# Attention stage: key stacks stored as two zero-padded 128-row copies, with full-height score and probability matmuls

A Trainium2 kernel in raw Bass, reviewed for correctness before it was run.

## The reference

~~~python
import numpy as np
import jax
import jax.numpy as jnp
def _softmax(x, axis=-1):
    return jax.nn.softmax(x, axis=axis)
def _gelu(x):
    return jax.nn.gelu(x, approximate=True)
def _silu(x):
    return jax.nn.silu(x)
def _sigmoid(x):
    return jax.nn.sigmoid(x)
def _layernorm(x, axis=-1, eps=1e-05):
    m = jnp.mean(x, axis=axis, keepdims=True)
    v = jnp.var(x, axis=axis, keepdims=True)
    return (x - m) / jnp.sqrt(v + eps)
def _scatter_add(tgt, idx, src, axis=0):
    return tgt.at[idx].add(src)
def _segment_sum(src, seg, n):
    return jax.ops.segment_sum(src, seg, n)
kernel_name = 'mk_seq_preln_d2_jaxref_r8_f60ef3'
def setup_inputs(seed: int=0):
    np.random.seed(seed)
    _w = jnp.asarray
    def _L0_attn_setup():
        import jax, jax.numpy as jnp
        import numpy as np
        B, S, D, H = (2, 256, 128, 16)
        MASK_VAL = -50000.0
        key = jax.random.key(seed)
        k1, k2, k3, k4 = jax.random.split(key, 4)
        s = 1.0 / np.sqrt(D)
        return {'x': jax.random.normal(k1, (B, S, D), dtype=jnp.float32), 'Wq': jax.random.normal(k2, (D, D), dtype=jnp.float32) * s, 'Wkv': jax.random.normal(k3, (D, 2 * D), dtype=jnp.float32) * s, 'Wo': jax.random.normal(k4, (D, D), dtype=jnp.float32) * s}
    _L0_attn_in = _L0_attn_setup()
    def _L0_ffn_setup():
        import jax, jax.numpy as jnp
        import numpy as np
        B, S, D, H, E = (8, 256, 128, 512, 16)
        key = jax.random.key(seed)
        ks = jax.random.split(key, 4)
        sd = 1.0 / np.sqrt(D).astype(np.float32)
        sh = 1.0 / np.sqrt(H).astype(np.float32)
        return {'x': jax.random.normal(ks[0], (B, S, D), jnp.float32), 'Wg': jax.random.normal(ks[1], (D, E), jnp.float32) * sd, 'bg': jnp.zeros((E,), jnp.float32), 'W1': jax.random.normal(ks[2], (E, D, H), jnp.float32) * sd, 'b1': jnp.zeros((E, H), jnp.float32), 'W2': jax.random.normal(ks[3], (E, H, D), jnp.float32) * sh, 'b2': jnp.zeros((E, D), jnp.float32)}
    _L0_ffn_in = _L0_ffn_setup()
    def _L1_attn_setup():
        import jax, jax.numpy as jnp
        import numpy as np
        import math
        B, L, D_MODEL = (8, 256, 128)
        D_INNER, D_SSM = (256, 128)
        KEY_DIM, VALUE_DIM, H = (96, 192, 4)
        DK, DV = (KEY_DIM // H, VALUE_DIM // H)
        D_CONV = 4
        EPS = 1e-05
        def _dwconv(x, w, b):
            y = jax.lax.conv_general_dilated(x, w, window_strides=(1,), padding=[(1, 2)], dimension_numbers=('NCH', 'OIH', 'NCH'), feature_group_count=x.shape[1])
            return y + b[None, :, None]
        def _l2norm(x):
            return x * jax.lax.rsqrt(jnp.sum(x * x, axis=-1, keepdims=True) + 1e-06)
        def _gated_delta_rule(q, k, v, beta, gk):
            qT = jnp.moveaxis(q, 2, 0)
            kT = jnp.moveaxis(k, 2, 0)
            vT = jnp.moveaxis(v, 2, 0)
            bT = jnp.moveaxis(beta, 2, 0)
            gT = jnp.moveaxis(gk, 2, 0)
            S0 = jnp.zeros((q.shape[0], q.shape[1], q.shape[3], v.shape[3]), q.dtype)
            def step(S, inp):
                qt, kt, vt, bt, gt = inp
                S = S * jnp.exp(gt)[..., None, None]
                u = bt[..., None] * (vt - jnp.einsum('bhk,bhkv->bhv', kt, S))
                S = S + jnp.einsum('bhk,bhv->bhkv', kt, u)
                ot = jnp.einsum('bhk,bhkv->bhv', qt, S)
                return (S, ot)
            _, o = jax.lax.scan(step, S0, (qT, kT, vT, bT, gT))
            return jnp.moveaxis(o, 0, 2)
        key = jax.random.key(seed)
        ks = jax.random.split(key, 20)
        def w(k, shape, fan_in):
            return jax.random.normal(k, shape, jnp.float32) / np.sqrt(fan_in)
        dt = jnp.exp(jax.random.uniform(ks[14], (H,)) * (math.log(0.1) - math.log(0.001)) + math.log(0.001))
        dt = jnp.clip(dt, 0.0001)
        dt_bias = dt + jnp.log(-jnp.expm1(-dt))
        A = jax.random.uniform(ks[13], (H,), minval=0.5, maxval=16.0)
        return {'x': jax.random.normal(ks[0], (B, L, D_MODEL), jnp.float32), 'W_in': w(ks[1], (D_MODEL, D_INNER), D_MODEL), 'conv_x_w': w(ks[2], (D_SSM, 1, D_CONV), D_CONV), 'conv_x_b': jnp.zeros((D_SSM,), jnp.float32), 'conv_z_w': w(ks[3], (D_SSM, 1, D_CONV), D_CONV), 'conv_z_b': jnp.zeros((D_SSM,), jnp.float32), 'W_q': w(ks[4], (D_SSM, KEY_DIM), D_SSM), 'W_k': w(ks[5], (D_SSM, KEY_DIM), D_SSM), 'W_v': w(ks[6], (D_SSM, VALUE_DIM), D_SSM), 'W_g': w(ks[7], (D_SSM, VALUE_DIM), D_SSM), 'W_gk': w(ks[8], (D_SSM, H), D_SSM), 'W_b': w(ks[9], (D_SSM, H), D_SSM), 'b_b': jnp.zeros((H,), jnp.float32), 'A_log': jnp.log(A), 'dt_bias': dt_bias, 'g_norm_w': jnp.ones((DV,), jnp.float32), 'W_so': w(ks[10], (VALUE_DIM, D_SSM), VALUE_DIM), 'W_out': w(ks[11], (D_INNER, D_MODEL), D_INNER)}
    _L1_attn_in = _L1_attn_setup()
    def _L1_ffn_setup():
        import jax, jax.numpy as jnp
        import numpy as np
        DIM = 128
        def _reference_tuple_inner(x, W_r, W_k, W_v, mu_r, mu_k):
            B, T, C = x.shape
            x_prev = jnp.concatenate([jnp.zeros((B, 1, C), x.dtype), x[:, :-1, :]], axis=1)
            xr = mu_r * x + (1.0 - mu_r) * x_prev
            xk = mu_k * x + (1.0 - mu_k) * x_prev
            r = jax.nn.sigmoid(jnp.einsum('btc,dc->btd', xr, W_r))
            k = jnp.einsum('btc,dc->btd', xk, W_k)
            k_act = jnp.square(jax.nn.relu(k))
            out = r * jnp.einsum('btc,dc->btd', k_act, W_v)
            new_state = x[:, -1, :]
            return (out, new_state)
        key = jax.random.key(seed)
        ks = jax.random.split(key, 6)
        B, T, C = (8, 256, DIM)
        x = jax.random.normal(ks[0], (B, T, C), dtype=jnp.float32)
        s = 1.0 / np.sqrt(C)
        W_r = jax.random.uniform(ks[1], (C, C), jnp.float32, -s, s)
        W_k = jax.random.uniform(ks[2], (C, C), jnp.float32, -s, s)
        W_v = jax.random.uniform(ks[3], (C, C), jnp.float32, -s, s)
        mu_r = jax.random.uniform(ks[4], (C,), jnp.float32)
        mu_k = jax.random.uniform(ks[5], (C,), jnp.float32)
        return {'x': x, 'W_r': W_r, 'W_k': W_k, 'W_v': W_v, 'mu_r': mu_r, 'mu_k': mu_k}
    _L1_ffn_in = _L1_ffn_setup()
    _d = {'L0_attn_x': _L0_attn_in['x'], 'L0_attn_Wq': _L0_attn_in['Wq'], 'L0_attn_Wkv': _L0_attn_in['Wkv'], 'L0_attn_Wo': _L0_attn_in['Wo'], 'L0_ffn_Wg': _L0_ffn_in['Wg'], 'L0_ffn_bg': _L0_ffn_in['bg'], 'L0_ffn_W1': _L0_ffn_in['W1'], 'L0_ffn_b1': _L0_ffn_in['b1'], 'L0_ffn_W2': _L0_ffn_in['W2'], 'L0_ffn_b2': _L0_ffn_in['b2'], 'L1_attn_W_in': _L1_attn_in['W_in'], 'L1_attn_conv_x_w': _L1_attn_in['conv_x_w'], 'L1_attn_conv_x_b': _L1_attn_in['conv_x_b'], 'L1_attn_conv_z_w': _L1_attn_in['conv_z_w'], 'L1_attn_conv_z_b': _L1_attn_in['conv_z_b'], 'L1_attn_W_q': _L1_attn_in['W_q'], 'L1_attn_W_k': _L1_attn_in['W_k'], 'L1_attn_W_v': _L1_attn_in['W_v'], 'L1_attn_W_g': _L1_attn_in['W_g'], 'L1_attn_W_gk': _L1_attn_in['W_gk'], 'L1_attn_W_b': _L1_attn_in['W_b'], 'L1_attn_b_b': _L1_attn_in['b_b'], 'L1_attn_A_log': _L1_attn_in['A_log'], 'L1_attn_dt_bias': _L1_attn_in['dt_bias'], 'L1_attn_g_norm_w': _L1_attn_in['g_norm_w'], 'L1_attn_W_so': _L1_attn_in['W_so'], 'L1_attn_W_out': _L1_attn_in['W_out'], 'L1_ffn_W_r': _L1_ffn_in['W_r'], 'L1_ffn_W_k': _L1_ffn_in['W_k'], 'L1_ffn_W_v': _L1_ffn_in['W_v'], 'L1_ffn_mu_r': _L1_ffn_in['mu_r'], 'L1_ffn_mu_k': _L1_ffn_in['mu_k']}
    _x0 = _d['L0_attn_x']
    _d['L0_attn_x'] = jax.random.normal(jax.random.fold_in(jax.random.key(seed), 1), (2, 1024, 128), dtype=_x0.dtype)
    del _x0
    return _d
def reference(L0_attn_x, L0_attn_Wq, L0_attn_Wkv, L0_attn_Wo, L0_ffn_Wg, L0_ffn_bg, L0_ffn_W1, L0_ffn_b1, L0_ffn_W2, L0_ffn_b2, L1_attn_W_in, L1_attn_conv_x_w, L1_attn_conv_x_b, L1_attn_conv_z_w, L1_attn_conv_z_b, L1_attn_W_q, L1_attn_W_k, L1_attn_W_v, L1_attn_W_g, L1_attn_W_gk, L1_attn_W_b, L1_attn_b_b, L1_attn_A_log, L1_attn_dt_bias, L1_attn_g_norm_w, L1_attn_W_so, L1_attn_W_out, L1_ffn_W_r, L1_ffn_W_k, L1_ffn_W_v, L1_ffn_mu_r, L1_ffn_mu_k):
    def _L0_attn_ref(x, Wq, Wkv, Wo):
        import jax, jax.numpy as jnp
        import numpy as np
        B, S, D, H = (2, 256, 128, 16)
        MASK_VAL = -50000.0
        b, sl, d = x.shape
        h = H
        hd = d // h
        scale = hd ** (-0.5)
        q = x @ Wq
        kv = x @ Wkv
        k, v = jnp.split(kv, 2, axis=-1)
        q = q.reshape(b, sl, h, hd).transpose(0, 2, 1, 3)
        k = k.reshape(b, sl, h, hd).transpose(0, 2, 1, 3)
        v = v.reshape(b, sl, h, hd).transpose(0, 2, 1, 3)
        dots = jnp.einsum('bhid,bhjd->bhij', q * scale, k)
        causal = jnp.tril(jnp.ones((sl, sl), dtype=bool))
        dots = jnp.where(causal, dots, MASK_VAL)
        attn = jax.nn.softmax(dots, axis=-1)
        out = jnp.einsum('bhij,bhjd->bihd', attn, v).reshape(b, sl, d)
        return out @ Wo
    def _L0_ffn_ref(x, Wg, bg, W1, b1, W2, b2):
        import jax, jax.numpy as jnp
        import numpy as np
        B, S, D, H, E = (8, 256, 128, 512, 16)
        d = x.shape[-1]
        xf = x.reshape(-1, d)
        n_tok = xf.shape[0]
        n_exp = Wg.shape[1]
        cap = -(-n_tok // n_exp)
        score = jax.nn.softmax(xf @ Wg + bg, axis=-1)
        gate = jnp.max(score, axis=-1)
        idx = jnp.argmax(score, axis=-1)
        onehot = jax.nn.one_hot(idx, n_exp, dtype=jnp.int32)
        pos = jnp.sum((jnp.cumsum(onehot, axis=0) - 1) * onehot, axis=-1)
        keep = pos < cap
        safe_pos = jnp.where(keep, pos, cap - 1)
        buf = jnp.zeros((n_exp, cap, d), x.dtype).at[idx, safe_pos].add(jnp.where(keep[:, None], xf, 0.0))
        h = jax.nn.relu(jnp.einsum('ecd,edh->ech', buf, W1) + b1[:, None, :])
        y = jnp.einsum('ech,ehd->ecd', h, W2) + b2[:, None, :]
        out = y[idx, safe_pos] * gate[:, None]
        out = jnp.where(keep[:, None], out, 0.0)
        return out.reshape(x.shape)
    def _L1_attn_ref(x, W_in, conv_x_w, conv_x_b, conv_z_w, conv_z_b, W_q, W_k, W_v, W_g, W_gk, W_b, b_b, A_log, dt_bias, g_norm_w, W_so, W_out):
        import jax, jax.numpy as jnp
        import numpy as np
        import math
        B, L, D_MODEL = (8, 256, 128)
        D_INNER, D_SSM = (256, 128)
        KEY_DIM, VALUE_DIM, H = (96, 192, 4)
        DK, DV = (KEY_DIM // H, VALUE_DIM // H)
        D_CONV = 4
        EPS = 1e-05
        def _dwconv(x, w, b):
            y = jax.lax.conv_general_dilated(x, w, window_strides=(1,), padding=[(1, 2)], dimension_numbers=('NCH', 'OIH', 'NCH'), feature_group_count=x.shape[1])
            return y + b[None, :, None]
        def _l2norm(x):
            return x * jax.lax.rsqrt(jnp.sum(x * x, axis=-1, keepdims=True) + 1e-06)
        def _gated_delta_rule(q, k, v, beta, gk):
            qT = jnp.moveaxis(q, 2, 0)
            kT = jnp.moveaxis(k, 2, 0)
            vT = jnp.moveaxis(v, 2, 0)
            bT = jnp.moveaxis(beta, 2, 0)
            gT = jnp.moveaxis(gk, 2, 0)
            S0 = jnp.zeros((q.shape[0], q.shape[1], q.shape[3], v.shape[3]), q.dtype)
            def step(S, inp):
                qt, kt, vt, bt, gt = inp
                S = S * jnp.exp(gt)[..., None, None]
                u = bt[..., None] * (vt - jnp.einsum('bhk,bhkv->bhv', kt, S))
                S = S + jnp.einsum('bhk,bhv->bhkv', kt, u)
                ot = jnp.einsum('bhk,bhkv->bhv', qt, S)
                return (S, ot)
            _, o = jax.lax.scan(step, S0, (qT, kT, vT, bT, gT))
            return jnp.moveaxis(o, 0, 2)
        b, l, _ = x.shape
        xz = jnp.swapaxes(x @ W_in, 1, 2)
        xc, zc = jnp.split(xz, 2, axis=1)
        xs = jax.nn.silu(_dwconv(xc, conv_x_w, conv_x_b))
        zs = jax.nn.silu(_dwconv(zc, conv_z_w, conv_z_b))
        xs = jnp.swapaxes(xs, 1, 2)
        q = (xs @ W_q).reshape(b, l, H, DK).transpose(0, 2, 1, 3)
        k = (xs @ W_k).reshape(b, l, H, DK).transpose(0, 2, 1, 3)
        v = (xs @ W_v).reshape(b, l, H, DV).transpose(0, 2, 1, 3)
        gk = -jnp.exp(A_log) * jax.nn.softplus(xs @ W_gk + dt_bias)
        gk = jnp.swapaxes(gk, 1, 2)
        beta = jnp.swapaxes(jax.nn.sigmoid(xs @ W_b + b_b), 1, 2)
        q = _l2norm(q)
        k = _l2norm(k)
        o = _gated_delta_rule(q, k, v, beta, gk)
        o = o.transpose(0, 2, 1, 3)
        g = (xs @ W_g).reshape(b, l, H, DV)
        o = o * jax.lax.rsqrt(jnp.mean(o * o, axis=-1, keepdims=True) + EPS) * g_norm_w
        o = o * (g * jax.nn.sigmoid(g))
        o = o.reshape(b, l, VALUE_DIM)
        y = o @ W_so
        y = jnp.concatenate([y, jnp.swapaxes(zs, 1, 2)], axis=-1)
        return y @ W_out
    def _L1_ffn_ref(x, W_r, W_k, W_v, mu_r, mu_k):
        import jax, jax.numpy as jnp
        import numpy as np
        DIM = 128
        def _reference_tuple_inner(x, W_r, W_k, W_v, mu_r, mu_k):
            B, T, C = x.shape
            x_prev = jnp.concatenate([jnp.zeros((B, 1, C), x.dtype), x[:, :-1, :]], axis=1)
            xr = mu_r * x + (1.0 - mu_r) * x_prev
            xk = mu_k * x + (1.0 - mu_k) * x_prev
            r = jax.nn.sigmoid(jnp.einsum('btc,dc->btd', xr, W_r))
            k = jnp.einsum('btc,dc->btd', xk, W_k)
            k_act = jnp.square(jax.nn.relu(k))
            out = r * jnp.einsum('btc,dc->btd', k_act, W_v)
            new_state = x[:, -1, :]
            return (out, new_state)
        return _reference_tuple_inner(x, W_r, W_k, W_v, mu_r, mu_k)[0]
    x = L0_attn_x
    x = x + _L0_attn_ref(_layernorm(x, axis=-1), L0_attn_Wq, L0_attn_Wkv, L0_attn_Wo)
    x = x + _L0_ffn_ref(_layernorm(x, axis=-1), L0_ffn_Wg, L0_ffn_bg, L0_ffn_W1, L0_ffn_b1, L0_ffn_W2, L0_ffn_b2)
    x = x + _L1_attn_ref(_layernorm(x, axis=-1), L1_attn_W_in, L1_attn_conv_x_w, L1_attn_conv_x_b, L1_attn_conv_z_w, L1_attn_conv_z_b, L1_attn_W_q, L1_attn_W_k, L1_attn_W_v, L1_attn_W_g, L1_attn_W_gk, L1_attn_W_b, L1_attn_b_b, L1_attn_A_log, L1_attn_dt_bias, L1_attn_g_norm_w, L1_attn_W_so, L1_attn_W_out)
    x = x + _L1_ffn_ref(_layernorm(x, axis=-1), L1_ffn_W_r, L1_ffn_W_k, L1_ffn_W_v, L1_ffn_mu_r, L1_ffn_mu_k)
    return x
_drawn_inputs = setup_inputs
def setup_inputs(seed=0):
    import zlib
    import numpy as np
    out = dict(_drawn_inputs(seed))
    spreads = {'L0_ffn_bg': (0.0, 0.1),
     'L0_ffn_b1': (0.0, 0.423),
     'L0_ffn_b2': (0.0, 0.295),
     'L1_attn_conv_x_b': (0.0, 0.1),
     'L1_attn_conv_z_b': (0.0, 0.1),
     'L1_attn_b_b': (0.0, 2.0),
     'L1_attn_g_norm_w': (1.0, 0.2)}
    factors = {'L1_ffn_W_r': 3.43, 'L1_ffn_mu_r': 6.885}
    for name, (base, spread) in spreads.items():
        noise = np.random.default_rng([zlib.crc32(name.encode()), seed]).standard_normal(out[name].shape)
        drawn = base * np.exp(spread * noise) if base else spread * noise
        out[name] = jnp.asarray(drawn.astype(out[name].dtype))
    for name, factor in factors.items():
        out[name] = (out[name] * factor).astype(out[name].dtype)
    return out
~~~

## The kernel before

This version passed the check below.

Parts that the change does not touch are left out, as marked.

~~~python
from contextlib import ExitStack
import concourse.bass as bass
from concourse import mybir
F32 = mybir.dt.float32
BF16 = mybir.dt.bfloat16
I32 = mybir.dt.int32
U32 = mybir.dt.uint32
ALU = mybir.AluOpType
ACT = mybir.ActivationFunctionType
AX = mybir.AxisListType
P = 128
B, S, D = 2, 1024, 128
NT = B * S
NB = NT // P
BPB = S // P
EPS = 1e-5
H, HD = 16, 8
HG = 4
GR = H // HG
NU = B * GR
SCALE = HD ** -0.5
NPART = 3
Q_TERM = [0, 0, 0, 1, 1, 2]
K_TERM = [0, 1, 2, 0, 1, 0]
NTERM = len(Q_TERM)
KROWS = NTERM * HD
KROWS_M = KROWS + NPART
MASK_VAL = -50000.0
E, FF = 16, 512
CAP = -(-NT // E)
FC = FF // P
WSLOT = 4
CH = 32
NC = S // CH
GH, DK, DV = 4, 24, 48
def score_tiles():
    for a in range(HG // 2):
        for qb in range(BPB):
            n = (qb + 1) * P
            for k0 in range(0, n, 512):
                for j in range(2):
                    yield a, j, qb, k0, min(512, n - k0)
def prob_tiles():
    for c in range(S // 512):
        for kb in range(4 * c + 4):
            q0 = max(kb * P, c * 512)
            yield c, kb, q0, (c + 1) * 512 - q0
STILES = list(score_tiles())
PTILES = list(prob_tiles())
NS = len(STILES)
NPT = len(PTILES)
LEAD = 1536
# ... lines 53 to 58 left out
            done += 1
        counts.append(done)
        if n < 2 * NPT:
            want += 2 * PTILES[n // 2][3]
    return counts
SENT = score_schedule()
class Count:
    def __init__(self, eng, sem):
        self.eng, self.sem, self.n = eng, sem, 0
    def fence(self, ins):
        self.n += 1
        ins.then_inc(self.sem, 1)
        self.eng.wait_ge(self.sem, self.n)
def program(nc, t):
    ctx = ExitStack()
    with ctx:
        def sb(name, shape, dt, stack=ctx):
            return stack.enter_context(nc.sbuf_tensor(name, shape, dt))
        def sem(name):
            return ctx.enter_context(nc.semaphore(name))
        ps = ctx.enter_context(nc.psum_tensor("ps", [P, 8, 512], F32))
        def bank(i):
            return ps[:, i, :]
        X = sb("X", [P, NB, D], F32)
        XN = sb("XN", [P, NB, D], F32)
        XT = sb("XT", [P, NT], F32)
        bst = sb("bst", [P, NB, 6], F32)
        mv = sb("mv", [P, NB, 2], F32)
        ve = sb("ve", [P, NB], F32)
        rstd = sb("rstd", [P, NB], F32)
        neghalf = sb("neghalf", [P, 2 * NB * B], F32)
        ident = sb("ident", [P, P], F32)
        identb = sb("identb", [P, P], BF16)
        ones = sb("ones", [P, P], F32)
        x_tok = t["L0_attn_x"].rearrange("b (k p) d -> p (b k) d", p=P)
        out_tok = t["out"].rearrange("b (k p) d -> p (b k) d", p=P)
        ld_x = [sem(f"ld_x{i}") for i in range(4)]
        ld_w = sem("ld_w")
        cst = sem("cst")
        ln_var = sem("ln_var")
        ln_rstd = sem("ln_rstd")
        ln_xn = sem("ln_xn")
        ln_tr = sem("ln_tr")
        ln_xt = sem("ln_xt")
        s_dve, s_act, s_pool = sem("s_dve"), sem("s_act"), sem("s_pool")
        s_out = sem("s_out")
        def ln_stats(v, q):
            for j in range(4 * q, 4 * q + 4):
                i = nc.vector.bn_stats(bst[:, j, :], X[:, j, :])
            v.fence(i)
            for j in range(4 * q, 4 * q + 4):
                i = nc.vector.bn_aggr(mv[:, j, :], bst[:, j, :])
            v.fence(i)
            nc.vector.tensor_scalar(ve[:, 4 * q:4 * q + 4], mv[:, 4 * q:4 * q + 4, 1], EPS, None,
                                    ALU.add).then_inc(ln_var, 1)
        def ln_power(pool, k, q):
            pool.wait_ge(ln_var, 4 * k + q + 1)
            nc.gpsimd.tensor_tensor(rstd[:, 4 * q:4 * q + 4], ve[:, 4 * q:4 * q + 4],
                                    neghalf[:, 0:4], ALU.pow).then_inc(ln_rstd, 1)
        def ln_apply(dve, k, q):
            dve.wait_ge(ln_rstd, 4 * k + q + 1)
            if k and q == 0:
                dve.wait_ge(ln_tr, 4 * k)
            for j in range(4 * q, 4 * q + 4):
                i = nc.vector.tensor_scalar(XN[:, j, :], X[:, j, :], mv[:, j, 0:1], rstd[:, j:j + 1],
                                            ALU.subtract, ALU.mult)
            i.then_inc(ln_xn, 1)
        def ln_transpose(pe, k, q, b):
            pe.wait_ge(ln_xn, 4 * k + q + 1)
            for j in range(4):
                i = nc.tensor.transpose(bank(b)[:, j * P:(j + 1) * P], XN[:, 4 * q + j, :], ident[:, :])
            i.then_inc(ln_tr, 1)
        def ln_copy(act, k, q, b):
            act.wait_ge(ln_tr, 4 * k + q + 1)
            nc.scalar.activation(XT[:, 512 * q:512 * q + 512], bank(b), ACT.Copy).then_inc(ln_xt, 1)
        W1s = sb("W1s", [P, WSLOT, FF], F32)
        W2s = sb("W2s", [P, WSLOT, FC, D], F32)
        Wg = sb("Wg", [P, E], F32)
        bgr = sb("bgr", [1, E], F32)
        b2t = sb("b2t", [P, E, D], F32)
        b2r = b2t[0:1, :, :]
        b1row = sb("b1row", [E * FC, P], F32)
        zero = sb("zero", [P, D], F32)
        Wn = sb("Wn", [P, 3, D], F32)
        mu = sb("mu", [P, 2], F32)
        om = sb("om", [P, 2], F32)
        d_ld = sem("d_ld")
        places = nc.dram_tensor("places", [2 * NT, D], F32, kind="Internal").ap()
        answers = nc.dram_tensor("answers", [NT, D], F32, kind="Internal").ap()
        b_w = [sem(f"b_w{i}") for i in range(WSLOT)]
        b_cw = sem("b_cw")
        b_zero = sem("b_zero")
        b_fill = sem("b_fill")
        b_y = sem("b_y")
        def expert_weights(sp, e):
            if e >= WSLOT:
                sp.wait_ge(b_y, e - WSLOT + 1)
            s = e % WSLOT
            sp.dma_start(W1s[:, s, :], t["L0_ffn_W1"][e]).then_inc(b_w[s], 16)
            sp.dma_start(W2s[:, s, :, :], t["L0_ffn_W2"][e].rearrange("(c p) d -> p c d", p=P)).then_inc(b_w[s], 16)
        def expert_constants(sp):
            sp.wait_ge(b_zero, 1)
            sp.dma_start(places[0:NT, :].rearrange("(k p) d -> p k d", p=P),
                         zero[:, :].unsqueeze(1).to_broadcast([P, NB, D])).then_inc(b_fill, 16)
            sp.dma_start(Wg[:, :], t["L0_ffn_Wg"]).then_inc(b_cw, 16)
            sp.dma_start(bgr[:, :], t["L0_ffn_bg"].rearrange("(a e) -> a e", a=1)).then_inc(b_cw, 16)
            sp.dma_start(b2r[:, :, :], t["L0_ffn_b2"].rearrange("(a e) d -> a e d", a=1)).then_inc(b_cw, 16)
            sp.dma_start(b1row[:, :], t["L0_ffn_b1"].rearrange("e (c p) -> (e c) p", p=P)).then_inc(b_cw, 16)
            for e in range(WSLOT):
                expert_weights(sp, e)
            for i, name in enumerate(("W_r", "W_k", "W_v")):
                sp.dma_start(Wn[:, i, :], t["L1_ffn_" + name]).then_inc(d_ld, 16)
            for i, name in enumerate(("mu_r", "mu_k")):
                sp.dma_start(mu[:, i:i + 1], t["L1_ffn_" + name].rearrange("(p a) -> p a", a=1)).then_inc(d_ld, 16)
        actx = ExitStack()
        Wq = sb("Wq", [P, D], F32, actx)
        Wkv = sb("Wkv", [P, 2 * D], F32, actx)
        WoP = sb("WoP", [P, GR, D], F32, actx)
        selD = sb("selD", [P, HG], F32, actx)
        maskS = sb("maskS", [P, P], BF16, actx)
        maskT = sb("maskT", [P, P], BF16, actx)
        QP = sb("QP", [P, NPART, NT], BF16, actx)
        KP = sb("KP", [P, NPART, NT], BF16, actx)
        rem = sb("rem", [P, 3, 512], F32, actx)
        V = sb("V", [P, NB, D], F32, actx)
        QS = sb("QS", [P, GR, HG // 2, S], BF16, actx)
        KS = sb("KS", [P, GR, HG // 2, S], BF16, actx)
        VX = sb("VX", [P, 2, BPB, HG, 32], F32, actx)
        PR = sb("PR", [P, 2, HG, 512], F32, actx)
        mx0 = sb("mx0", [P, 2, 2, HG // 2, BPB], F32, actx)
        mx1 = sb("mx1", [P, 2, 2, HG // 2, BPB // 2], F32, actx)
        m3 = sb("m3", [P, 2, 2, NPART, HG // 2 * BPB], BF16, actx)
        mr = sb("mr", [P, 2, 2, HG // 2 * BPB], F32, actx)
        MT = sb("MT", [NPART * HG * BPB, 2, P], BF16, actx)
        OT = sb("OT", [P, GR, S], F32, actx)
        RC = sb("RC", [P, 2, 4 * HG], F32, actx)
        Dq = nc.dram_tensor("Dq", [H, NTERM, HD, NT], BF16, kind="Internal").ap()
        Dk = nc.dram_tensor("Dk", [H, NTERM, HD, NT], BF16, kind="Internal").ap()
        a_wz = sem("a_wz")
        a_pps = sem("a_pps")
        a_hi = sem("a_hi")
        a_rem = sem("a_rem")
        a_mid = sem("a_mid")
        a_part = sem("a_part")
        a_vps = sem("a_vps")
        a_v = sem("a_v")
        a_dq = sem("a_dq")
        a_dk = sem("a_dk")
        a_stk = [sem(f"a_stk{i}") for i in range(GR)]
        a_s = sem("a_s")
        a_mx = sem("a_mx")
        a_m3 = sem("a_m3")
        a_mtp = sem("a_mtp")
        a_mt = sem("a_mt")
        a_mrow = [sem(f"a_mrow{i}") for i in range(2)]
        a_st = sem("a_st")
        a_p = sem("a_p")
        a_pv = sem("a_pv")
        a_vx = sem("a_vx")
        a_ot = sem("a_ot")
        a_bc = sem("a_bc")
        a_rc = sem("a_rc")
        a_sp = sem("a_sp")
        a_on = sem("a_on")
        a_y = sem("a_y")
        a_x = sem("a_x")
        SB = (0, 1)
        PVB, MB = 6, 7
        def loads(sp):
            for i in range(4):
                sp.dma_start(X[:, 4 * i:4 * i + 4, :], x_tok[:, 4 * i:4 * i + 4, :]).then_inc(ld_x[i], 16)
            sp.dma_start(Wq[:, :], t["L0_attn_Wq"]).then_inc(ld_w, 16)
            sp.dma_start(Wkv[:, :], t["L0_attn_Wkv"]).then_inc(ld_w, 16)
            sp.wait_ge(a_wz, 1)
            wo = t["L0_attn_Wo"].rearrange("(g e d) n -> e d g n", g=GR, e=HG)
            for e in range(HG):
                sp.dma_start(WoP[32 * e:32 * e + HD, :, :], wo[e]).then_inc(ld_w, 16)
        def a_sync(sp):
            for b in range(B):
                sp.wait_ge(a_part, 4 * (b + 1))
                cols = slice(b * S, (b + 1) * S)
                for n in range(NTERM):
                    sp.dma_start(Dq[:, n, :, cols], QP[:, Q_TERM[n], cols]).then_inc(a_dq, 16)
                    sp.dma_start(Dk[:, n, :, cols], KP[:, K_TERM[n], cols]).then_inc(a_dk, 16)
                if b == 0:
                    for u in range(GR):
                        stack_loads(sp, u)
                    expert_constants(sp)
            max_rows(sp, 0)
            for u in range(NU):
                if u + 1 < NU:
                    max_rows(sp, u + 1)
                if u + GR < NU:
                    stack_loads(sp, u + GR)
        def stack_loads(sp, u):
            b, g = divmod(u, GR)
            sp.wait_ge(a_dq, 16 * NTERM * (b + 1))
            sp.wait_ge(a_dk, 16 * NTERM * (b + 1))
            if u == 0:
                sp.wait_ge(a_wz, 2)
            if b:
                sp.wait_ge(a_pv, NPT * (u - GR + 1))
            for j in range(2):
                for dst, src in ((QS, Dq), (KS, Dk)):
                    sp.dma_start(dst[64 * j:64 * j + KROWS, g, :, :],
                                 src[4 * g + j:4 * g + 4:2, :, :, b * S:(b + 1) * S].rearrange("a n d t -> (n d) a t")
                                 ).then_inc(a_stk[g], 16)
        def max_rows(q, u):
            q.wait_ge(a_mt, u + 1)
            half = NPART * HG // 2 * BPB
            for j in range(2):
                q.dma_start(QS[64 * j + KROWS:64 * j + KROWS_M, u % GR, :, :].rearrange("n a (k p) -> n (a k) p", p=P),
                            MT[half * j:half * j + half, u % 2, :]).then_inc(a_mrow[u % 2], 16)
        def a_pool(pool, c):
            nc.gpsimd.memset(WoP[:, :, :], 0.0).then_inc(a_wz, 1)
            c.fence(nc.gpsimd.memset(ident[:, :], 0.0))
            nc.gpsimd.affine_select(out=ident[:, :], in_=ident[:, :], compare_op=ALU.not_equal, fill=1.0,
                                    base=0, pattern=[[-1, P]], channel_multiplier=1).then_inc(cst, 1)
            nc.gpsimd.memset(neghalf[:, :], -0.5).then_inc(cst, 1)
            for q in range(4):
                if q == 0:
                    pool.wait_ge(cst, 2)
                ln_power(pool, 0, q)
            c.fence(nc.gpsimd.memset(identb[:, :], 0.0))
            nc.gpsimd.affine_select(out=identb[:, :], in_=identb[:, :], compare_op=ALU.not_equal, fill=1.0,
                                    base=0, pattern=[[-1, P]], channel_multiplier=1).then_inc(cst, 1)
            pool.wait_ge(cst, 3)
            nc.gpsimd.memset(KS[:, :, :, :], 1.0).then_inc(a_wz, 1)
            pool.wait_ge(a_wz, 2)
            nc.gpsimd.memset(ones[:, :], 1.0).then_inc(cst, 1)
            c.fence(nc.gpsimd.memset(maskS[:, :], 0.0))
            nc.gpsimd.affine_select(out=maskS[:, :], in_=maskS[:, :], compare_op=ALU.is_ge, fill=MASK_VAL,
                                    base=0, pattern=[[-1, P]], channel_multiplier=1).then_inc(cst, 1)
            c.fence(nc.gpsimd.memset(maskT[:, :], 0.0))
            nc.gpsimd.affine_select(out=maskT[:, :], in_=maskT[:, :], compare_op=ALU.is_ge, fill=MASK_VAL,
                                    base=0, pattern=[[1, P]], channel_multiplier=-1).then_inc(cst, 1)
            c.fence(nc.gpsimd.memset(selD[:, :], 0.0))
            nc.gpsimd.affine_select(out=selD[:, :], in_=selD[:, :], compare_op=ALU.not_equal, fill=1.0,
                                    base=-HD, pattern=[[-32, HG]], channel_multiplier=1).then_inc(cst, 1)
            nc.gpsimd.memset(zero[:, :], 0.0).then_inc(b_zero, 1)
            c.fence(nc.gpsimd.memset(VX[:, :, :, :, :], 0.0))
            c.fence(nc.gpsimd.memset(VX[:, :, :, :, HD:HD + 1], 1.0))
            for u in range(NU):
                b, g = divmod(u, GR)
                pool.wait_ge(a_v, 2 * (b + 1))
                if u >= 2:
                    pool.wait_ge(a_pv, NPT * (u - 1))
                nc.gpsimd.tensor_copy(
                    VX[:, u % 2, :, :, 0:HD],
                    V[:, b * BPB:(b + 1) * BPB, 32 * g:32 * g + 32].rearrange("p k (e d) -> p k e d", d=HD),
                ).then_inc(a_vx, 1)
        PIECES = [(c, w) for c in range(4) for w in range(2)]
        def a_pe(pe):
            pe.wait_ge(cst, 2)
            for c in range(4):
                ln_transpose(pe, 0, c, MB)
                pe.wait_ge(ln_xt, c + 1)
                if c == 0:
                    pe.wait_ge(ld_w, 96)
                for w in range(2):
                    n = 2 * c + w
                    if n >= 4:
                        pe.wait_ge(a_part, n - 3)
                    lhs = Wq[:, :] if w == 0 else Wkv[:, 0:D]
                    nc.tensor.matmul(bank(n % 4), lhs, XT[:, 512 * c:512 * c + 512],
                                     start=True, stop=True).then_inc(a_pps, 1)
                if c >= 2:
                    pe.wait_ge(a_v, c - 1)
                for j in range(4):
                    i = nc.tensor.matmul(bank(4 + c % 2)[:, j * P:(j + 1) * P],
                                         XT[:, (4 * c + j) * P:(4 * c + j + 1) * P], Wkv[:, D:2 * D],
                                         start=True, stop=True)
                i.then_inc(a_vps, 1)
            pe.wait_ge(cst, 7)
            pe.wait_ge(a_v, 4)
            for i in range(NS):
                score_piece(pe, 0, i)
            transpose_max(pe, 0)
            for u in range(NU):
                next_scores(pe, u + 1, 0)
                pe.wait_ge(a_mrow[u % 2], 32 * (u // 2 + 1))
                pe.wait_ge(a_vx, u + 1)
                for n in range(2 * NPT):
                    prob_piece(pe, u, n)
                    next_scores(pe, u + 1, n + 1)
                    if n % 2 == 0 and n >= 2:
                        times_v(pe, u, n // 2 - 1)
                    if n == 4 and u >= 1:
                        turn_sums(pe, u - 1, 1)
                    if n == 7 and u >= 1:
                        spread_sums(pe, u - 1, 1)
                    if n == 9 and u == GR:
                        project_out(pe, 0)
                    if n == 14:
                        turn_sums(pe, u, 0)
                    if n == 17:
                        spread_sums(pe, u, 0)
                times_v(pe, u, NPT - 1)
                if u + 1 < NU:
                    transpose_max(pe, u + 1)
            turn_sums(pe, NU - 1, 1)
            spread_sums(pe, NU - 1, 1)
            project_out(pe, 1)
        def next_scores(pe, u, n):
            if u < NU:
                for i in range(SENT[n - 1] if n else 0, SENT[n]):
                    score_piece(pe, u, i)
        def score_piece(pe, u, i):
            a, j, qb, k0, n = STILES[i]
            g = u % GR
            if i == 0:
                pe.wait_ge(a_stk[g], 16 * 4 * (u // GR + 1))
            m = u * NS + i
            if m >= 2:
                pe.wait_ge(a_mx, m - 1)
            diag = k0 + n == (qb + 1) * P
            o = bank(4 + m % 2)
            r = slice(64 * j, 64 * j + KROWS)
            mm = nc.tensor.matmul(o[:, 0:n], QS[r, g, a, qb * P:(qb + 1) * P], KS[r, g, a, k0:k0 + n],
                                  start=True, stop=not diag)
            if diag:
                mm = nc.tensor.matmul(o[:, n - P:n], identb[:, :], maskS[:, :], start=False, stop=True)
            mm.then_inc(a_s, 1)
        def transpose_max(pe, u):
            pe.wait_ge(a_m3, u + 1)
            if u >= 1:
                pe.wait_ge(a_mt, u)
            if u >= 1:
                pe.wait_ge(a_on, 2 * u - 1)
            nc.tensor.transpose(bank(MB).bitcast(BF16)[0:NPART * HG * BPB, 0:P],
                                m3[:, u % 2, :, :, :].rearrange("p j n k -> p (j n k)"), identb[:, :]).then_inc(a_mtp, 1)
        def prob_piece(pe, u, n):
            c, kb, q0, w = PTILES[n // 2]
            m = 2 * NPT * u + n
            if m >= 2:
                pe.wait_ge(a_p, m - 1)
            g = u % GR
            diag = q0 == kb * P
            for j in range(2):
                r = slice(64 * j, 64 * j + KROWS_M)
                mm = nc.tensor.matmul(bank(2 * (n % 2) + j)[:, 0:w], KS[r, g, n % 2, kb * P:(kb + 1) * P],
                                      QS[r, g, n % 2, q0:q0 + w], start=True, stop=not diag)
            for j in range(2):
                if diag:
                    mm = nc.tensor.matmul(bank(2 * (n % 2) + j)[:, 0:P], identb[:, :], maskT[:, :],
                                          start=False, stop=True)
            mm.then_inc(a_st, 1)
        def times_v(pe, u, i):
            c, kb, q0, w = PTILES[i]
            last = 4 * c + 3
            pe.wait_ge(a_p, 2 * NPT * u + 2 * i + 2)
            if kb == 0 and 2 * u + c >= 1:
                pe.wait_ge(a_ot, 2 * u + c)
            for e in range(HG):
                mm = nc.tensor.matmul(bank(PVB)[32 * e:32 * e + 32, q0 - c * 512:512],
                                      VX[:, u % 2, kb, e, :], PR[:, i % 2, e, 0:w],
                                      start=kb == 0, stop=kb == last)
            mm.then_inc(a_pv, 1)
        def turn_sums(pe, u, c):
            n = 2 * u + c
            pe.wait_ge(a_ot, n + 1)
            pe.wait_ge(a_mt, min(u + 1 + c, NU))
            if n >= 1:
                pe.wait_ge(a_on, n)
            if n == 2 * GR:
                pe.wait_ge(a_x, 2)
            for j in range(4):
                q0 = c * 512 + j * P
                mm = nc.tensor.matmul(bank(MB)[:, HG * j:HG * j + HG], OT[:, u % GR, q0:q0 + P], selD[:, :],
                                      start=True, stop=True)
            mm.then_inc(a_bc, 1)
        def spread_sums(pe, u, c):
            n = 2 * u + c
            pe.wait_ge(a_rc, n + 1)
            for j in range(4):
                for e in range(HG):
                    r = RC[:, n % 2, HG * j + e:HG * j + e + 1].to_broadcast([P, 32])
                    mm = nc.tensor.matmul(bank(MB)[32 * e:32 * e + 32, j * P:(j + 1) * P], r, ident[:, :],
                                          start=True, stop=True)
            mm.then_inc(a_sp, 1)
        def project_out(pe, b):
            pe.wait_ge(a_on, 8 * (b + 1))
            for k in range(2):
                if k or b:
                    pe.wait_ge(a_x, 2 * b + k)
                for j in range(4):
                    kb = 4 * k + j
                    for g in range(GR):
                        mm = nc.tensor.matmul(bank(MB)[:, j * P:(j + 1) * P], OT[:, g, kb * P:(kb + 1) * P],
                                              WoP[:, g, :], start=g == 0, stop=g == GR - 1)
                mm.then_inc(a_y, 1)
        def a_act(act):
            for n in range(len(PIECES) + 1):
                if n % 2 == 0 and n < 8:
                    ln_copy(act, 0, n // 2, MB)
                if n < len(PIECES):
                    part_hi(act, n)
                if n >= 1:
                    part_mid(act, n - 1)
                if n % 2 == 1:
                    q = n // 2
                    act.wait_ge(a_vps, q + 1)
                    nc.scalar.activation(V[:, 4 * q:4 * q + 4, :].rearrange("p k d -> p (k d)"),
                                         bank(4 + q % 2), ACT.Copy).then_inc(a_v, 1)
            copy_max(act, 0)
            for u in range(NU):
                for n in range(2 * NPT):
                    m = 2 * NPT * u + n
                    i = n // 2
                    c, kb, q0, w = PTILES[i]
                    if kb == 1 and n % 2 == 0 and c == 1:
                        copy_out(act, u, 0)
                    if kb == 1 and n % 2 == 0 and c == 0 and u >= 1:
                        copy_out(act, u - 1, 1)
                    act.wait_ge(a_st, m + 1)
                    if NPT * u + i >= 2:
                        act.wait_ge(a_pv, NPT * u + i - 1)
                    nc.scalar.activation(PR[:, i % 2, 2 * (n % 2):2 * (n % 2) + 2, 0:w],
                                         ps[:, 2 * (n % 2):2 * (n % 2) + 2, 0:w], ACT.Exp).then_inc(a_p, 1)
                if u + 1 < NU:
                    copy_max(act, u + 1)
            copy_out(act, NU - 1, 1)
        def dst_parts(n):
            c, w = PIECES[n]
            return (QP if w == 0 else KP), slice(512 * c, 512 * c + 512), (SCALE if w == 0 else 1.0)
        def part_hi(act, n):
            dst, cols, s = dst_parts(n)
            act.wait_ge(a_pps, n + 1)
            nc.scalar.activation(dst[:, 0, cols], bank(n % 4), ACT.Copy, scale=s).then_inc(a_hi, 1)
        def part_mid(act, n):
            dst, cols, s = dst_parts(n)
            act.wait_ge(a_rem, n + 1)
            nc.scalar.activation(dst[:, 1, cols], rem[:, n % 3, :], ACT.Copy).then_inc(a_mid, 1)
        def copy_max(act, u):
            act.wait_ge(a_mtp, u + 1)
            if u >= 2:
                act.wait_ge(a_mrow[u % 2], 32 * (u // 2))
            nc.scalar.activation(MT[:, u % 2, :], bank(MB).bitcast(BF16)[0:NPART * HG * BPB, 0:P],
                                 ACT.Copy).then_inc(a_mt, 1)
        def copy_out(act, u, c):
            act.wait_ge(a_pv, NPT * u + (C0T if c == 0 else NPT))
            if u == GR:
                act.wait_ge(a_y, 2)
            nc.scalar.activation(OT[:, u % GR, c * 512:c * 512 + 512], bank(PVB), ACT.Copy).then_inc(a_ot, 1)
        def a_dve(dve, v):
            for q in range(4):
                dve.wait_ge(ld_x[q], 16)
                ln_stats(v, q)
            for n in range(len(PIECES) + 1):
                if n % 2 == 0 and n < 8:
                    ln_apply(dve, 0, n // 2)
                if n < len(PIECES):
                    dst, cols, s = dst_parts(n)
                    dve.wait_ge(a_hi, n + 1)
                    if n >= 3:
                        dve.wait_ge(a_part, n - 2)
                    nc.vector.scalar_tensor_tensor(rem[:, n % 3, :], bank(n % 4), s, dst[:, 0, cols],
                                                   ALU.mult, ALU.subtract).then_inc(a_rem, 1)
                if n >= 1:
                    dst, cols, s = dst_parts(n - 1)
                    dve.wait_ge(a_mid, n)
                    nc.vector.tensor_tensor(dst[:, 2, cols], rem[:, (n - 1) % 3, :], dst[:, 1, cols],
                                            ALU.subtract).then_inc(a_part, 1)
            for u in range(NU):
                for i in range(NS):
                    reduce_piece(dve, u, i)
                    if i == SENT[5] - 1 and u >= 2:
                        reciprocal(dve, u - 2, 1)
                    if i == SENT[8] - 1 and u >= 2:
                        normalise(dve, u - 2, 1)
                    if i == SENT[10] - 1 and u == GR + 1:
                        residual(dve, 0)
                    if i == SENT[15] - 1 and u >= 1:
# ... lines 532 to 539 left out
        def reduce_piece(dve, u, i):
            a, j, qb, k0, n = STILES[i]
            m = u * NS + i
            if i == 0 and u >= 2:
                dve.wait_ge(a_mtp, u - 1)
            dve.wait_ge(a_s, m + 1)
            o = mx0[:, u % 2, j, a, qb:qb + 1] if k0 == 0 else mx1[:, u % 2, j, a, qb - 4:qb - 3]
            nc.vector.tensor_reduce(o, bank(4 + m % 2)[:, 0:n], AX.X, ALU.max).then_inc(a_mx, 1)
        def unit_max(dve, v, u):
# ... lines 549 to 556 left out
        def reciprocal(dve, u, c):
            n = 2 * u + c
            dve.wait_ge(a_bc, n + 1)
            nc.vector.reciprocal(RC[:, n % 2, :], bank(MB)[:, 0:4 * HG]).then_inc(a_rc, 1)
        def normalise(dve, u, c):
            n = 2 * u + c
            dve.wait_ge(a_sp, n + 1)
            o = OT[:, u % GR, c * 512:c * 512 + 512]
            nc.vector.tensor_tensor(o, bank(MB), o, ALU.mult).then_inc(a_on, 1)
        def residual(dve, b):
            for k in range(2):
                dve.wait_ge(a_y, 2 * b + k + 1)
                x = X[:, 8 * b + 4 * k:8 * b + 4 * k + 4, :].rearrange("p k d -> p (k d)")
                nc.vector.tensor_tensor(x, bank(MB), x, ALU.add).then_inc(a_x, 1)
        actx.close()
        cctx = ExitStack()
        NH = NC // 2 * B
# ... lines 574 to 603 left out
        BT = sb("BT", [P, E, D], F32, bctx)
        BTT = sb("BTT", [P, 2, P], F32, bctx)
        hs = sb("hs", [P, 2, FC, P], F32, bctx)
        YS = sb("YS", [P, E, D], F32, bctx)
        G = sb("G", [P, NB, D], F32, bctx)
# ... lines 609 to 671 left out
        def b_pe(pe):
# ... lines 673 to 689 left out
            for e in range(E):
# ... lines 691 to 694 left out
                if e >= 2:
                    pe.wait_ge(b_ra, e - 1)
                    pe.wait_ge(b_rv, e - 1)
                else:
                    pe.wait_ge(b_idx, 1)
                    pe.wait_ge(b_b1, 2)
# ... lines 701 to 814 left out
        HT = S // 2
        HC = NC // 2
        NPJ = 2 * DK + 2 * DV + 2
        PJG = 3
        NG = -(-NH // PJG)
        RW = DV + 32
        RG = 512 // RW
        NR = -(-NH // RG)
        LP_ = 1
        KQ = W1s[:, :, :].rearrange("p a b -> p (a b)").rearrange("p (n c) -> p n c", c=64)
        XS = W2s[:, :, :, :].rearrange("p a b c -> p (a b c)")
        ZS = XN[:, :, :].rearrange("p k d -> p (k d)")
        KN = XT[:, 0:NH * 32].rearrange("p (n k) -> p n k", k=32)
        QN = XT[:, NH * 32:2 * NH * 32].rearrange("p (n k) -> p n k", k=32)
        XC = sb("XC", [P, B, S + 3], F32, cctx)
        ZC = sb("ZC", [P, B, S + 3], F32, cctx)
        PJ = sb("PJ", [P, NH, NPJ], F32, cctx)
# ... lines 832 to 836 left out
        R = sb("R", [P, NH, RW], F32, cctx)
# ... lines 838 to 840 left out
        YT = ZC[:, :, 0:HT]
        Sx = sb("Sx", [P, B, 2, DV], F32, cctx)
        Win = sb("Win", [P, 2 * D], F32, cctx)
        WC = sb("WC", [P, GH, NPJ], F32, cctx)
        wgb = sb("wgb", [P, 2, GH], F32, cctx)
        WS = sb("WS", [P, 2, D], F32, cctx)
# ... lines 847 to 915 left out
        def band(h):
            return slice(32 * h, 32 * h + 32)
        def half_cols(b, hf):
            return slice(b * S + hf * HT, b * S + hf * HT + HT)
        def rowwise(x, w):
            return x.unsqueeze(2).to_broadcast([x.shape[0], NH, w])
        def c_loads(sp):
            sp.wait_ge(b_x, NB)
            sp.wait_ge(c_wz, 1)
            T = lambda n: t["L1_attn_" + n]
# ... lines 926 to 942 left out
            jobs.append((gn[:, :], T("g_norm_w").rearrange("(a v) -> a v", a=1).to_broadcast([P, DV])))
            for dst, src in jobs:
                sp.dma_start(dst, src).then_inc(c_ld, 16)
        C_LD = 16 * (1 + 6 + 5 * GH + 1 + 4 + 1)
        def c_pool(pool, c):
# ... lines 948 to 1011 left out
        def c_pe(pe):
# ... lines 1013 to 1024 left out
            for hf in range(2):
# ... lines 1026 to 1087 left out
                for c in range(HC):
# ... lines 1089 to 1094 left out
                    for b in range(B):
                        n = b * HC + c
                        pe.wait_ge(c_u[b], k + 1)
                        nc.tensor.matmul(bank(4 + b)[:, 0:DV], KDx[:, n, :], Wd[:, n, 0:DV],
                                         start=True, stop=True).then_inc(c_sp[b], 1)
                        o = bank((6 if c < 8 else 0) + b)[:, c % 8 * DV:(c % 8 + 1) * DV]
                        nc.tensor.matmul(o, QGx[:, n, :], Sx[:, b, k % 2, :], start=True, stop=False)
                        nc.tensor.matmul(o, ATx[:, n, :], Wd[:, n, 0:DV], start=False, stop=True).then_inc(c_o[b], 1)
# ... lines 1103 to 1119 left out
        def c_act(act, ca):
# ... lines 1121 to 1133 left out
            for hf in range(2):
# ... lines 1135 to 1151 left out
                if hf == 0:
                    act.wait_ge(c_z, 5)
                else:
                    act.wait_ge(c_w, NR)
                for h in range(GH):
# ... lines 1157 to 1177 left out
                for g in range(2):
                    for b in range(B):
                        act.wait_ge(c_o[b], hf * HC + 8 * g + 8)
                        n = b * HC + 8 * g
                        nc.scalar.activation(Os[:, n:n + 8, 0:DV],
                                             bank((6 if g == 0 else 0) + b)[:, 0:8 * DV].rearrange(
                                                 "p (n v) -> p n v", v=DV), ACT.Copy).then_inc(c_oe, 1)
                for b in range(B):
# ... lines 1186 to 1189 left out
        def c_dve(dve, v):
# ... lines 1191 to 1210 left out
            for hf in range(2):
# ... lines 1212 to 1304 left out
                for b in range(B):
                    dve.wait_ge(c_f, 2 * hf + b + 1)
                    k0 = b * BPB + hf * 4
                    x = X[:, k0:k0 + 4, :].rearrange("p k d -> p (k d)")
                    nc.vector.tensor_tensor(x, bank(4 + b), x, ALU.add).then_inc(c_fx, 1)
        cctx.close()
        WT = sb("WT", [P, 3, D], F32)
        XP = sb("XP", [P, B, 1 + S], F32)
        XPW = sb("XPW", [P, 2, 2, 512], F32)
        XM = sb("XM", [P, 2, NT], F32)
        KA = sb("KA", [P, NT], F32)
        SG = sb("SG", [P, NB, D], F32)
# ... lines 1317 to 1339 left out
        def d_pe(pe):
# ... lines 1341 to 1348 left out
            for q in range(5):
                if q < 4:
                    cols = slice(512 * q, 512 * q + 512)
                    pe.wait_ge(d_mx, 2 * q + 1)
                    for j in range(4):
# ... lines 1354 to 1455 left out
def kernel(**inputs):
# ... lines 1457 to 1462 left out
    for name in inputs:
        a = _np.ascontiguousarray(inputs[name])
        arrays[f"in_{name}_dram"] = a
        tensors[name] = nc.dram_tensor(f"in_{name}_dram", a.shape, _mybir.dt.from_np(a.dtype),
                                       kind="ExternalInput").ap()
    tensors["out"] = nc.dram_tensor("out_0_dram", (B, S, D), _mybir.dt.float32, kind="ExternalOutput").ap()
# ... lines 1469 to 1472 left out
~~~

## The change

The key stack KS gets one slot per head parity j. Each slot is zero outside its own 64-row half, so score and probability matmuls can contract over all 128 partitions instead of a 48-row or 51-row slice. QS is cleared at the start so that its max rows and padding rows add nothing to the score pass. For the second batch, small DMAs from the `zero` tile clear the old max rows before the new stacks are scored. The counts on `a_wz` and `a_stk` are raised to match the extra memsets and DMAs.

~~~diff
--- before.py
+++ after.py
@@ -181,9 +181,9 @@
         KP = sb("KP", [P, NPART, NT], BF16, actx)
         rem = sb("rem", [P, 3, 512], F32, actx)
         V = sb("V", [P, NB, D], F32, actx)
         QS = sb("QS", [P, GR, HG // 2, S], BF16, actx)
-        KS = sb("KS", [P, GR, HG // 2, S], BF16, actx)
+        KS = sb("KS", [P, 2, GR, HG // 2, S], BF16, actx)
         VX = sb("VX", [P, 2, BPB, HG, 32], F32, actx)
         PR = sb("PR", [P, 2, HG, 512], F32, actx)
         mx0 = sb("mx0", [P, 2, 2, HG // 2, BPB], F32, actx)
         mx1 = sb("mx1", [P, 2, 2, HG // 2, BPB // 2], F32, actx)
@@ -254,13 +254,18 @@
             b, g = divmod(u, GR)
             sp.wait_ge(a_dq, 16 * NTERM * (b + 1))
             sp.wait_ge(a_dk, 16 * NTERM * (b + 1))
             if u == 0:
-                sp.wait_ge(a_wz, 2)
+                sp.wait_ge(a_wz, 4)
+            if u == GR:
+                sp.wait_ge(b_zero, 1)
             if b:
                 sp.wait_ge(a_pv, NPT * (u - GR + 1))
             for j in range(2):
-                for dst, src in ((QS, Dq), (KS, Dk)):
+                if b:
+                    sp.dma_start(QS[64 * j + KROWS:64 * j + KROWS_M, g, :, :],
+                                 zero[0:NPART * HG // 2 * S // (2 * D), :].bitcast(BF16)).then_inc(a_stk[g], 16)
+                for dst, src in ((QS, Dq), (KS[:, j], Dk)):
                     sp.dma_start(dst[64 * j:64 * j + KROWS, g, :, :],
                                  src[4 * g + j:4 * g + 4:2, :, :, b * S:(b + 1) * S].rearrange("a n d t -> (n d) a t")
                                  ).then_inc(a_stk[g], 16)
         def max_rows(q, u):
@@ -282,10 +287,13 @@
             c.fence(nc.gpsimd.memset(identb[:, :], 0.0))
             nc.gpsimd.affine_select(out=identb[:, :], in_=identb[:, :], compare_op=ALU.not_equal, fill=1.0,
                                     base=0, pattern=[[-1, P]], channel_multiplier=1).then_inc(cst, 1)
             pool.wait_ge(cst, 3)
-            nc.gpsimd.memset(KS[:, :, :, :], 1.0).then_inc(a_wz, 1)
-            pool.wait_ge(a_wz, 2)
+            c.fence(nc.gpsimd.memset(KS[:, :, :, :, :].rearrange("p j g a s -> p (j g a s)").bitcast(F32), 0.0))
+            for j in range(2):
+                nc.gpsimd.memset(KS[64 * j + 32:64 * j + 64, j, :, :, :], 1.0).then_inc(a_wz, 1)
+                pool.wait_ge(a_wz, j + 2)
+            nc.gpsimd.memset(QS[:, :, :, :].rearrange("p g a s -> p (g a s)").bitcast(F32), 0.0).then_inc(a_wz, 1)
             nc.gpsimd.memset(ones[:, :], 1.0).then_inc(cst, 1)
             c.fence(nc.gpsimd.memset(maskS[:, :], 0.0))
             nc.gpsimd.affine_select(out=maskS[:, :], in_=maskS[:, :], compare_op=ALU.is_ge, fill=MASK_VAL,
                                     base=0, pattern=[[-1, P]], channel_multiplier=1).then_inc(cst, 1)
@@ -366,16 +374,15 @@
         def score_piece(pe, u, i):
             a, j, qb, k0, n = STILES[i]
             g = u % GR
             if i == 0:
-                pe.wait_ge(a_stk[g], 16 * 4 * (u // GR + 1))
+                pe.wait_ge(a_stk[g], 16 * (4 if u < GR else 10))
             m = u * NS + i
             if m >= 2:
                 pe.wait_ge(a_mx, m - 1)
             diag = k0 + n == (qb + 1) * P
             o = bank(4 + m % 2)
-            r = slice(64 * j, 64 * j + KROWS)
-            mm = nc.tensor.matmul(o[:, 0:n], QS[r, g, a, qb * P:(qb + 1) * P], KS[r, g, a, k0:k0 + n],
+            mm = nc.tensor.matmul(o[:, 0:n], QS[:, g, a, qb * P:(qb + 1) * P], KS[:, j, g, a, k0:k0 + n],
                                   start=True, stop=not diag)
             if diag:
                 mm = nc.tensor.matmul(o[:, n - P:n], identb[:, :], maskS[:, :], start=False, stop=True)
             mm.then_inc(a_s, 1)
@@ -394,11 +401,10 @@
                 pe.wait_ge(a_p, m - 1)
             g = u % GR
             diag = q0 == kb * P
             for j in range(2):
-                r = slice(64 * j, 64 * j + KROWS_M)
-                mm = nc.tensor.matmul(bank(2 * (n % 2) + j)[:, 0:w], KS[r, g, n % 2, kb * P:(kb + 1) * P],
-                                      QS[r, g, n % 2, q0:q0 + w], start=True, stop=not diag)
+                mm = nc.tensor.matmul(bank(2 * (n % 2) + j)[:, 0:w], KS[:, j, g, n % 2, kb * P:(kb + 1) * P],
+                                      QS[:, g, n % 2, q0:q0 + w], start=True, stop=not diag)
             for j in range(2):
                 if diag:
                     mm = nc.tensor.matmul(bank(2 * (n % 2) + j)[:, 0:P], identb[:, :], maskT[:, :],
                                           start=False, stop=True)
~~~

## The check

The check is the build for the chip, then a run in the instruction-level simulator with its race detector on. The run must end, and the outputs must be finite and agree with the reference within bounds. The ways it can end:

A. it passes
B. a data race: two accesses to the same memory (SBUF, PSUM or DRAM) that nothing orders, a PSUM bank conflict among them
C. a semaphore race: a wait that different increments can meet, or an increment or clear that is not ordered with a wait and can change what the wait sees
D. deadlock or hang: instructions wait on each other for ever, whether the build finds the cycle, the simulator stops, or the run times out
E. NaN or inf turns up in an output or on the way
F. wrong values: finite, but they differ from the reference by more than the check allows
G. a read of memory that was never written or still holds another tile's data, or an access out of bounds
H. the build refuses the kernel: no space, an operand or instruction that the hardware rules do not allow, or a check of the builder such as low-precision accumulation
I. the chip stops the program with an error

## The review, before the run

**Algebra of the padded contraction.** `KS[:, j]` holds keys in rows 64j..64j+47, ones in rows 64j+48..64j+63 and zeros in the other half. The ones come from `memset(KS[64 * j + 32:64 * j + 64, j, ...], 1.0)`; rows 64j+32..64j+47 are then overwritten by the stack load.
- The other half of QS is multiplied by zero. It is finite, because every QS row is memset and rows 0..47 and 64..111 are loaded before the first score.
- QS padding rows 51..63 and 115..127 stay zero for the whole stage.
- The max rows, 48..50 and 112..114, must be zero while scores run and filled for probabilities.

**Max rows, first batch.** The QS memset gives zero. `max_rows(u)` waits for `a_mt`, which follows `copy_max`, `transpose_max`, `a_m3` and every score reduction of u. No score matmul of u can therefore still be reading those rows. Scores of u+1 use another g.

**Max rows, second batch.** Old maxima of u-4 remain in slot g, and the new DMA clears them.
- It is issued after `sp.wait_ge(a_pv, NPT * (u - GR + 1))`. That follows every probability matmul of u-4, and those followed PE's wait on `a_mrow`. The earlier max-row write and its reads are both ordered before the clear.
- The scores wait for the clear through `a_stk`, and `max_rows(u)` comes after the scores.

**Counts.**
- `a_wz`: WoP 1, the KS ones 2 and 3, QS 4. SP waits for 1, then 4; Pool waits for 2 and 3.
- `a_stk[g]`: 4 DMAs in the first batch give 64. The second batch adds 2×3 = 6, for a total of 160, and `16 * (4 if u < GR else 10)` matches. The second batch's increments cannot come before the first wait is met, since SP waits on `a_pv`.
- `cst` still reaches 7 in the same order. The zero memset of KS is fenced before the ones.

**Deadlock.** Pool reaches the QS memset after needing only `ln_var` and its own semaphores, none of which depend on the stack loads. `b_zero` also comes from Pool ahead of any wait on `a_pv`, and SP has already waited for it in `expert_constants`.

**Capacity.** The visible persistent tensors take about 54,000 bytes per partition. The attention tensors grow from about 118,400 to 134,800 because KS goes from 16 to 32 KiB. The total is about 188,800 bytes, under the roughly 208 KiB usable that the Trainium skill's page "SBUF — State Buffer" gives.

**Reuse of the space afterwards.** Everything before KS keeps its address; VX, PR and OT move up by 16 KiB. Low addresses now meet the longer KS, whose last read comes before the last reads of VX and OT. The expert stage needs the second residual, which follows the last projection's read of OT. The hidden allocations prevent a complete check.

**Operand rules.** The ones memsets start at partitions 32 and 96 and span 32 each. The float32 views have even length and an aligned start. The matmuls use all 128 partitions from 0, and PSUM banks and start/stop flags are unchanged. Both sides of the clear are BF16, so the SP DMA does no cast.

**Least trusted place.** The clear writes `QS[64 * j + KROWS:64 * j + KROWS_M, g, :, :]`, shaped [3, 2, 1024], from `zero[0:24, :].bitcast(BF16)`, shaped [24, 256]. Both hold 6144 elements, and all 24 source partitions were written.
- The existing `max_rows` DMA already pairs [3, 16, 128] with [48, 128], and the Dq store pairs [16, 8, 1024] with [128, 1024]. Unequal shapes are therefore accepted, but in both the last dims agree.
- Here they do not: 1024 against 256. The destination is contiguous as [3, 2048], so a common form [3, 8, 256] exists with three dims. A builder that did not merge `a` and `s` first would need four dims and might refuse.

**Numerics.** Only exact zeros are added to the sums. A changed fp32 summation order could flip a near-tied expert choice, but this is unlikely.

Chances: A 0.76, B 0.05, C 0.02, D 0.02, E 0.01, F 0.03, G 0.02, H 0.08, I 0.01.

Forecast: A

## The result

The version passed the check.

## Which parts matter

Each of these was run through the same check:

- the change without its part at lines 258 to 258 (from `sp.wait_ge(a_wz, 2)`) of the kernel before: failed with a data race ("RaceCondition: Single-core race (core 0) / WRITE(QS) without proper synchronization with prior op WRITE(QS) which is Pool instruction #19, but this WRITE is only synchronized with Pool instructions through #17. The current op is SDMA packets on HWDGE queue of SP (qSPDynamicHW) engines 0,1,2,3,4,5,6,7,8,9,10,11,12,13,14,15 (#22 on engine 0). / Prior Instruction I-316 :  PL Memset wait:S[a_wz]>=3 out=[dt.float32@QS_set:[[4096, 128], [1, 4096]]] mode=Const constant=0  update:S[a_wz]++1")
- the change without its part at lines 286 to 287 (from `nc.gpsimd.memset(KS[:, :, :, :], 1.0).then_inc(a_wz, 1)`) of the kernel before: deadlocked ("DeadlockException: Deadlock detected! / simulate(): machine quiescent with 58 timeline(s) still parked — deadlock: /   core 0 I-1699: parked on DeviceAcquire { device: Engine { engine: PE, component: WAIT_STAGE }, role: OTHER, parts: DeviceParts { mask: 65535, mode: 0 } }")
- the change without its part at lines 376 to 400 (from `r = slice(64 * j, 64 * j + KROWS)`) of the kernel before: was refused by the build ("IndexError: slice (Some(0), Some(128), None) for dimension 3 is out of range [0, 2] for [128, 2, 4, 2, 1024] /   line 1451, in program: @block.tensor /   line 1453, in _: a_pe(pe)")

## Why

The change makes every score and probability matmul contract over 128 rows instead of 48 or 51. Rows that earlier matmuls never touched must now be finite, and in one operand zero. Waits that covered two setup memsets must cover more.

**First fills against first loads.** `a_wz` rises on four Pool memsets: WoP to 1, the ones of `KS[:, 0]` to 2, the ones of `KS[:, 1]` to 3, QS to 4. SP issues the first stack DMA after `sp.wait_ge(a_wz, 4)`. The run that kept the old wait for 2 stopped with a race on QS: the DMA write was unordered against the Pool memset `out=[dt.float32@QS_set:[[4096, 128], [1, 4096]]]`. So 2 is too low; as the QS memset supplies the fourth increment, 3 would not cover it either. By the same count, the old wait would also leave the second ones memset unordered with the load of `KS[:, 1]`; that run stopped before showing it. It left out the added wait on `b_zero` as well and failed first on QS, so it says nothing of that line. `expert_constants` waits on `b_zero` earlier in SP's order.

**Wait and increments must move together.** Pool's `a_wz` increments all lie in `a_pool` ahead of its unit loop. SP's wait lies in the first `stack_loads`. With the old memset lines kept, Pool raises `a_wz` only to 2, so SP waits for a 4 that no instruction supplies. PE waits for `a_stk` from loads that SP never issues, and Pool's unit loop in turn depends on PE through `a_pv`. That run deadlocked with a PE wait stage among the parked timelines; which wait I-1699 is, the message does not say.

**Shape of KS.** The run with the old matmul lines was refused: a slice of 0 to 128 fell on dimension 3 of `[128, 2, 4, 2, 1024]`. This fits the first score tile, where `k0` is 0 and `n` is 128. It shows that the new index is needed. It does not test the zero padding.

**Zero padding.** KS is zeroed and fenced, then rows 32–63 of slot 0 and 96–127 of slot 1 become ones. The loads overwrite the first sixteen of each with keys. The QS memset makes rows 51–63 and 115–127 zero. Without it those rows would never be written, and a full-height matmul would read them. Not run.

**Clearing old max rows.** For units 4 to 7, slot `g` still holds the max rows of unit u−4. The clear follows `sp.wait_ge(a_pv, NPT * (u - GR + 1))`, where NPT is 12, so unit 4 waits for 12. PE issues the last `times_v` of a unit after all its probability matmuls, and those follow its wait on `a_mrow`. The new maxima are written after `a_mt`, which comes after the unit's scores. Source and destination both hold 6144 elements: 3 × 2 × 1024 and 24 × 256. The pass shows that the builder takes these unequal shapes.

**Count on `a_stk`.** Four DMAs in the first batch give 64; six more give 160, which `16 * (4 if u < GR else 10)` requires. The old formula gives 128 in the second batch, which can be met while loads are still in flight. Not run.

The evidence does not settle whether leaving out the clear would push the output past the bounds. A term common to a whole query row cancels in the softmax quotient unless the exponentials overflow or underflow. Not run.

## On a chip

The pass gives no chip timing, so whether the full-height contraction is faster there is open; nothing shown measures it. The new 3-row clear would by the Trainium skill's page "DMA: Bandwidth & Descriptors" use few engines, with the sequencer posting the rest of its semaphore count at once, so on a chip too only the full 160 on `a_stk` means that all data has landed. No chip run is shown.

## The review in hindsight

The review forecast A and was right. The deciding steps were the two counts: "`a_wz`: WoP 1, the KS ones 2 and 3, QS 4" and "for a total of 160". The first is borne out from both sides. Lowering the wait gave a race on QS, and removing increments while keeping the wait at 4 gave a deadlock. The second agrees with the pass, but no run isolates it.

The place that it trusted least, the clear between [3, 2, 1024] and [24, 256], was accepted. No other DMA shown settled how the builder handles unequal last dims, so leaving 0.08 on H was fair; the element count alone could not close it.

One argument was thin: on reuse of space after the attention stage, it placed the last read of KS before those of VX and OT and said that the expert stage needs the second residual, but quoted no line that orders the later writers of the moved addresses. It admitted that hidden allocations prevented a full check, and the pass shows no race reported there.

## What to carry to other kernels

When a change adds setup writes counted on one semaphore, recount the increments and the wait together: here a wait too low raced and a wait above the last increment deadlocked. When extra DMAs share a semaphore, wait for the full sum, because by the DMA page an intermediate value does not tell which bytes have landed. When a contraction is widened from a slice to all rows, list for each added row who writes it and what value it holds at every pass that reads it.
